# A change to a kernel

A Trainium2 kernel in raw Bass. Each change is traced through the code before it is run; then its result is given, and at the end why.

## The inputs

From the reference program:

~~~python
kernel_name = 'mk_xattn_ffn_d1_seqx_r4_4ab581'
~~~

The reference program's inputs, by name, type and shape:

~~~text
x: float32 [64, 128, 256]
ctx_1024: float32 [64, 128, 256]
L0_xattn_Wq: float32 [256, 256]
L0_xattn_bq: float32 [256]
L0_xattn_Wk: float32 [256, 256]
L0_xattn_bk: float32 [256]
L0_xattn_Wv: float32 [256, 256]
L0_xattn_bv: float32 [256]
L0_ffn_Wg: float32 [16, 256]
L0_ffn_W1: float32 [16, 256, 256]
L0_ffn_b1: float32 [16, 256]
L0_ffn_W2: float32 [16, 256, 256]
L0_ffn_b2: float32 [16, 256]
L0_ffn_W3: float32 [16, 256, 256]
L0_ffn_b3: float32 [16, 256]
~~~

## The kernel

This version passes the check below. Parts that the changes do not touch are left out, as marked.

~~~python
from contextlib import ExitStack
import concourse.bass as bass
from concourse import mybir
F32 = mybir.dt.float32
F16 = mybir.dt.float16
I32 = mybir.dt.int32
ALU = mybir.AluOpType
ACT = mybir.ActivationFunctionType
AX_X = mybir.AxisListType.X
P = 128
GB = 4
TB = 2
TS = 4
WS = 32.0
EPS = 1e-5
TOPK, NGRP, TOPG, ROUTE_SCALE = 4, 4, 2, 2.5
NOWHERE = 40000.0
SENTINEL = 9.0
STAGES = 4
def xattn_moe_kernel(nc, x, ctxT, wqkv, qk_bias, bv, wgT, wexpT, b13, b2, out):
    B, S, D = x.shape
    NE = b2.shape[0]
    DC = D // P
    T = B * S
    NB = T // P
    NG = NB // GB
    GT = GB * P
    EG = NE // NGRP
    W13 = 2 * D
    WE = DC * W13 + DC * D
    TR = TB * P
    NT = T * TOPK // TR + NE
    REG = T + TR
    ROW = 2 * D + 4 * NE
    W_AT, TO_AT = D, D + NE
    SCORE_SCALE = 1.0 / (float(D) ** 0.5)
    assert S == P and DC == 2 and NG % 2 == 0 and NG >= 2 * STAGES and NE == NG and NT % TS == 0 and NE == 16
    x_rows = x.rearrange("(g b) s d -> g s b d", b=GB)
    rows_dram = nc.dram_tensor("expert_rows", [NE * REG + TR, ROW // 2], I32).ap()
    x2_dram = nc.dram_tensor("x2_rows", [T, D], F32).ap()
    y_dram = nc.dram_tensor("y_rows", [T * TOPK, D], F32).ap()
    x2_rows = x2_dram.rearrange("(g b s) d -> g s b d", b=GB, s=P)
    with ExitStack() as stack:
        def sb(name, shape, dt=F32):
            return stack.enter_context(nc.sbuf_tensor(name, shape, dt))
        def sem(name):
            return stack.enter_context(nc.semaphore(name))
        banks = [stack.enter_context(nc.psum_tensor(f"bank{i}", [P, 512], F32)) for i in range(8)]
# ... lines 49 to 58 left out
        before = sb("before", [P, P], F16)
# ... lines 60 to 72 left out
        wg_lo = sb("wg_lo", [P, DC, NE], F16)
        stage = sb("stage", [P, 2, WE])
        wexp = sb("wexp", [P, NE, 2, WE], F16)
        b13s = sb("b13s", [P, 2, DC, NE])
        xin = sb("xin", [P, 2, GB, D])
# ... lines 78 to 138 left out
        ends = sb("ends", [1, 5, 2 * NE])
        past = stage[:, :, :].rearrange("p q w -> p (q w)")[0:1, 0:NT * NE].rearrange("p (j e) -> p j e", j=NT)
        spare = x2T[:, :, :, :].rearrange("p h c t -> p (h c t)").bitcast(F32)[0:1, 0:4 * NT].rearrange("p (n j) -> p n j", n=4)
        tile_e, tile_b, tile_r, tile_s = (spare[:, k] for k in range(4))
# ... lines 143 to 153 left out
        CB = 2
        NC = NB // CB
# ... lines 156 to 168 left out
        k_done, k_ok, v_done, v_ok, q_done, q_ok = sem("k_done"), sem("k_ok"), sem("v_done"), sem("v_ok"), sem("q_done"), sem("q_ok")
        e_hi, e_lo = sem("e_hi"), sem("e_lo")
        score_done, smax_ok, nmax_ok, prob_ok = sem("score_done"), sem("smax_ok"), sem("nmax_ok"), sem("prob_ok")
        rinv_ok, p_turned, p_ok, att_done, x2_ok = sem("rinv_ok"), sem("p_turned"), sem("p_ok"), sem("att_done"), sem("x2_ok")
# ... lines 173 to 175 left out
        pad_in, spare_in, table, pad_ok, table_ok = sem("pad_in"), sem("spare_in"), sem("table"), sem("pad_ok"), sem("table_ok")
# ... lines 177 to 185 left out
        SEL_AT, READ_AT, ROUTE_OPS = 18, 30, 33
        ROOT_OPS = 17
        REFINEMENTS = 3
        def wait(eng, s, value):
            if isinstance(value, int) and value <= 0:
                return
            eng.wait_ge(s, value)
        def arrived(eng, sems, g, par, per=16):
            eng.wait_ge(sems[par], per * (g // 2 + 1) if isinstance(g, int) else (per // 2) * (g - par) + per)
        def settled(eng, sems, g, par, per=16):
            if isinstance(g, int):
                wait(eng, sems[par], per * (g // 2))
            else:
                eng.wait_ge(sems[par], (per // 2) * (g - par))
        def pipeline(eng, step):
            def run(t, odd):
                def at(s, f):
                    if not isinstance(t, int) or 0 <= t - s < NG:
                        f(t - s, (odd + s) % 2)
                step(at, t)
            for t in range(-1, STAGES):
                run(t, t % 2)
            with eng.Fori(STAGES // 2, NG // 2 - 1) as i:
                run(2 * i, 0)
                run(2 * i + 1, 1)
            for t in range(NG - 2, NG + STAGES - 1):
                run(t, t % 2)
        def tiles(eng, body, first=True, last=False, with_experts=True):
            rounds = []
            def round_(j0):
                if with_experts:
                    regs = [eng.alloc_register(f"expert{n}_{len(rounds)}") for n in range(2 * TS)]
                    rounds.append(j0)
                    eng.load(regs, tile_exp[0:1, bass.ds(j0, 2 * TS)])
                    experts = [eng.snap(reg, donate=True, min_val=0, max_val=NE - 1) for reg in regs]
                for k in range(TS):
                    body(j0 + k, k, (lambda n, k=k: experts[TS + k - n]) if with_experts else None)
# ... lines 223 to 228 left out
        def tile_arrived(eng, j, slot):
            eng.wait_ge(t_in[slot], 16 * (j // TS + 1) if isinstance(j, int) else (16 // TS) * (j - slot) + 16)
        block = stack.enter_context(nc.Block())
        @block.sync
        def _(sp):
# ... lines 234 to 238 left out
            def load(g, par):
                wait(sp, c_lo, DC * (g - 1))
                sp.dma_start(cin[:, par], ctxT[g]).then_inc(c_in[par], 16)
                wait(sp, xn_ok, g - 1)
                sp.dma_start(xin[:, par], x_rows[g]).then_inc(x_in[par], 16)
                wait(sp, e_lo, g - 1)
                sp.dma_start(stage[:, par], wexpT[g]).then_inc(e_in[par], 16)
                if isinstance(g, int) and g == 1:
                    sp.wait_ge(setup_ok, 1)
                    for b in range(TB):
                        sp.dma_start(rows_dram[NE * REG + b * P:NE * REG + (b + 1) * P, :], pad_row[:, :].bitcast(I32)).then_inc(spare_in, 16)
            def load_again(g, par):
                settled(sp, x2_out, g, par)
                wait(sp, x2n_ok, GB * (g - 1))
                sp.dma_start(x2[:, par], x_rows[g]).then_inc(x_again[par], 16)
            def store(g, par):
                sp.wait_ge(x2_ok, GB * (g + 1))
                sp.dma_start(x2_rows[g], x2[:, par]).then_inc(x2_out[par], 16)
            def step(at, t):
                at(-1, load)
                at(0, load_again)
                at(1, store)
            pipeline(sp, step)
            sp.wait_ge(pad_ok, 1)
            for e in range(NE):
                row = sp.value_load(pad_to[0:1, e:e + 1], min_val=0, max_val=NE * REG)
                sp.dma_start(rows_dram[bass.ds(row, TR), :].rearrange("(b p) w -> p b w", p=P),
                             pad_row[:, :].bitcast(I32).rearrange("p (a w) -> p a w", a=1).broadcast_to([P, TB, ROW // 2])).then_inc(pad_in, 16)
            for par in range(2):
                sp.wait_ge(x2_out[par], 16 * NG // 2)
            sp.wait_ge(table_ok, 1)
            sp.wait_ge(spare_in, 16 * TB)
            sp.wait_ge(pad_in, 16 * NE)
            for par in range(2):
                sp.wait_ge(rows_out[par], 16 * GB * TOPK * NG // 2)
            def load_tile(j, slot, _):
                row = sp.value_load(tile_row[0:1, bass.ds(j + TS, 1)], min_val=0, max_val=NE * REG)
                wait(sp, t_turned, j - TS + 1)
                wait(sp, wt_ok, j - TS + 1)
                sp.dma_start(tin_i[:, slot], rows_dram[bass.ds(row, TR), :].rearrange("(b p) w -> p b w", p=P)).then_inc(t_in[slot], 16)
            tiles(sp, load_tile, with_experts=False)
            def load_sum(n, par):
                if isinstance(n, int) and n == 0:
                    for k in range(2):
                        sp.wait_ge(y_out[k], 16 * TB * NT // 2)
                wait(sp, part_ok, n - 1)
                sp.dma_start(y4[par].rearrange("p b k d -> p b (k d)"), y_dram[bass.ds(n * (CB * P * TOPK), CB * P * TOPK), :]
                             .rearrange("(b p k) d -> p b (k d)", b=CB, k=TOPK)).then_inc(y_in[par], 16)
                wait(sp, res_ok, n - 1)
                sp.dma_start(x2r[:, par], x2_dram[bass.ds(n * (CB * P), CB * P), :].rearrange("(b p) d -> p b d", p=P)).then_inc(x2_in[par], 16)
            for n in range(2):
                load_sum(n, n)
            with sp.Fori(1, NC // 2) as i:
                load_sum(2 * i, 0)
                load_sum(2 * i + 1, 1)
        @block.gpsimd
        def _(pool):
            n = [0]
            def const(ins):
                n[0] += 1
                ins.then_inc(const_ok, 1)
            pad_f = pad_row[:, :].bitcast(F32)
            const(pool.memset(ident[:, :], 0.0))
            const(pool.memset(before[:, :], 1.0))
            const(pool.memset(lower[:, :, :], 1.0))
            const(pool.memset(ones16[:, :], 1.0))
            const(pool.memset(half[:, :], -0.5))
            const(pool.memset(pad_f[:, 0:TO_AT], 0.0))
            const(pool.iota(pad_f[:, TO_AT:TO_AT + NE], [[0, NE]], base=int(NOWHERE), channel_multiplier=1,
                            allow_small_or_imprecise_dtypes=True))
            const(pool.iota(first_row[:, :], [[1, NE]], base=0, channel_multiplier=0, allow_small_or_imprecise_dtypes=True))
            const(pool.iota(token4[:, :], [[TOPK * P, NB]], base=-1, channel_multiplier=TOPK, allow_small_or_imprecise_dtypes=True))
            const(pool.iota(tile_no[:, :], [[1, NT]], base=0, channel_multiplier=0, allow_small_or_imprecise_dtypes=True))
            pool.wait_ge(const_ok, n[0])
            const(pool.affine_select(out=ident[:, :], in_=ident[:, :], compare_op=ALU.not_equal, fill=1.0, base=0,
                                     pattern=[[-1, P]], channel_multiplier=1))
            const(pool.affine_select(out=before[:, :], in_=before[:, :], compare_op=ALU.is_gt, fill=0.0, base=0,
                                     pattern=[[1, P]], channel_multiplier=-1))
            const(pool.affine_select(out=lower[:, :, :], in_=lower[:, :, :], compare_op=ALU.is_gt, fill=0.0, base=0,
                                     pattern=[[1, NGRP], [-1, NGRP]], channel_multiplier=0))
            const(pool.tensor_scalar(first_row[:, :], first_row[:, :], float(REG), 1.0, ALU.mult, ALU.add))
            pool.wait_ge(const_ok, n[0])
            pool.tensor_copy(ident16[:, :], ident[:, :]).then_inc(setup_ok, 1)
            def carry(k):
                wait(pool, carried, k)
                pool.tensor_tensor(pool_carrier[:, :], half[:, 0:1], half[:, 1:2], ALU.add).then_inc(carried, 1)
            def scatter(g, par):
                pool.wait_ge(route, ROUTE_OPS * (g + 1))
                pool.wait_ge(row_lo, g + 1)
                carry(g)
                for b in range(GB):
                    for k in range(TOPK):
                        pool.indirect_dma_start(rows_dram, bass.IndirectOffsetOnAxis(ap=row_at[:, par, b, k:k + 1], axis=0),
                                                rows_i[:, par, b], None).then_inc(rows_out[par], 16)
            def step(at, t):
                at(3, scatter)
            pipeline(pool, step)
            def send(j, slot, _):
                par = slot % 2
                pool.wait_ge(to_ok, j + 1)
                pool.wait_ge(yw_ok, TB * (j + 1))
                carry(j + NG)
                for b in range(TB):
                    pool.indirect_dma_start(y_dram, bass.IndirectOffsetOnAxis(ap=y_to[:, par, b:b + 1], axis=0),
                                            yw[:, par, b], None, bounds_check=T * TOPK - 1, oob_is_err=False).then_inc(y_out[par], 16)
            tiles(pool, send, first=False, with_experts=False)
            for par in range(2):
                pool.wait_ge(y_out[par], 16 * TB * NT // 2)
        @block.scalar
        def _(act):
            act.wait_ge(small_in, 16 * 5)
            act.mul(whi[:, :, :, :], wraw, WS).then_inc(w_ok, 1)
            act.mul(wg_hi[:, :, :], wg_raw[:, :, :], WS).then_inc(w_ok, 1)
            act.mul(bv_row[:, 0], bv_raw, WS).then_inc(w_ok, 1)
            def norm(g, par):
                act.wait_ge(root_ok, ROOT_OPS * (g + 1))
                wait(act, x_turned, DC * g)
                for b in range(GB):
                    last = act.activation(xn[:, b], xin[:, par, b], ACT.Identity, bias=shift[:, b:b + 1],
                                          scale=root[:, REFINEMENTS, b:b + 1])
                last.then_inc(xn_ok, 1)
            def norm2(g, par):
                act.wait_ge(root_ok, ROOT_OPS * (g + 3))
                wait(act, row_lo, g)
                for b in range(GB):
                    act.activation(x2n[:, b], x2[:, par, b], ACT.Identity, bias=shift[:, GB + b:GB + b + 1],
                                   scale=root[:, REFINEMENTS, GB + b:GB + b + 1]).then_inc(x2n_ok, 1)
            def values(g, par):
                for c in range(2):
                    act.wait_ge(v_done, 2 * g + c + 1)
                    wait(act, att_done, 2 * (g - 1))
                    act.mul(vv[:, par, 2 * c:2 * c + 2], ps_proj[c][:, :].rearrange("p (b f) -> p b f", b=2), 1.0 / WS).then_inc(v_ok, 1)
            def split_c(g, par):
                arrived(act, c_in, g, par)
                for c in range(DC):
                    wait(act, v_done, 2 * g)
                    act.copy(cT[:, 0, c], cin[:, par, c]).then_inc(c_hi, 1)
            def split_e(g, par):
                arrived(act, e_in, g, par)
                act.mul(wexp[:, bass.ds(g, 1), 0, :].rearrange("p a w -> p (a w)"), stage[:, par], WS).then_inc(e_hi, 1)
            def split_x(g, par):
                for c in range(DC):
                    act.wait_ge(x_turned, DC * g + c + 1)
                    wait(act, q_done, DC * g)
                    act.copy(xT[:, 0, c], ps_turn[c][:, :]).then_inc(x_hi, 1)
            def keys(g, par):
                for c in range(DC):
                    act.wait_ge(k_done, DC * g + c + 1)
                    wait(act, score_done, g - 1)
                    act.activation(kT[:, par, c], ps_proj[c][:, :], ACT.Identity, bias=qkb[:, 1, c:c + 1], scale=1.0 / WS).then_inc(k_ok, 1)
            def queries(g, par):
                for c in range(DC):
                    act.wait_ge(q_done, DC * g + c + 1)
                    act.activation(qT[:, par, c], ps_proj[c][:, :], ACT.Identity, bias=qkb[:, 0, c:c + 1], scale=1.0 / WS).then_inc(q_ok, 1)
            def exponentials(g, par):
                act.wait_ge(nmax_ok, g + 1)
                wait(act, p_turned, g)
                wait(act, rinv_ok, g)
                for b in range(GB):
                    act.activation(prob[:, b], ps_score[:, b * P:(b + 1) * P], ACT.Exp, bias=nmax[:, b:b + 1],
                                   scale=SCORE_SCALE, accum_out=psums[:, b:b + 1]).then_inc(prob_ok, 1)
            def copy_p(g, par):
                act.wait_ge(p_turned, g + 1)
                wait(act, att_done, 2 * g)
                act.copy(pT[:, :, :], ps_prob[:, :].rearrange("p (b q) -> p b q", b=GB)).then_inc(p_ok, 1)
            def row_halves(g, par):
                act.wait_ge(x2n_ok, GB * (g + 1))
                settled(act, rows_out, g, par, 16 * GB * TOPK)
                act.copy(rows[:, par, :, 0:D], x2n[:, :, :]).then_inc(row_hi, 1)
            def copy_x2T(g, par):
                for h in range(2):
                    act.wait_ge(x2_turned, 2 * g + h + 1)
                    wait(act, gate_done, g)
                    act.copy(x2T[:, :, :, h * 2 * P:(h + 1) * 2 * P],
                             ps_turn[h][:, :].bitcast(F16).rearrange("p (h c t) -> p h c t", h=2, c=DC)).then_inc(x2T_ok, 1)
            def gate(g, par):
                act.wait_ge(gate_done, g + 1)
                wait(act, route, ROUTE_OPS * (g - 1) + SEL_AT)
                act.activation(gexp[:, :, :], ps_prob[:, 0:GB * NE].rearrange("p (b e) -> p b e", b=GB), ACT.Exp,
                               scale=-1.0 / WS).then_inc(gexp_ok, 1)
            def step(at, t):
                at(1, exponentials)
                at(0, keys)
                at(1, copy_p)
                at(0, norm)
                at(0, split_x)
                at(0, values)
                at(2, norm2)
                at(2, row_halves)
                at(0, queries)
                at(2, copy_x2T)
                at(-1, split_c)
                at(2, gate)
                at(-1, split_e)
            pipeline(act, step)
            act.wait_ge(score_done, NG)
            act.wait_ge(att_done, 2 * NG)
            act.dma_start(b2all.rearrange("p e d -> p (e d)"),
                          b2.rearrange("(a e) d -> a (e d)", a=1).broadcast_to([P, NE * D])).then_inc(b2_ok, 16)
            act.wait_ge(b2_ok, 16)
            act.mul(b2all, b2all, WS * WS).then_inc(b2_scaled, 1)
            act.wait_ge(table_ok, 1)
            def hidden(j, slot, e):
                par = slot % 2
                act.wait_ge(h_done, j + 1)
                wait(act, hid_ok, DC * (j - 1))
                for c in range(DC):
                    act.activation(silu[:, par, c], ps_h1[par][:, c * TR:(c + 1) * TR], ACT.Silu,
                                   bias=b13s[:, 0, c, bass.ds(e, 1)], scale=1.0 / WS).then_inc(silu_ok, 1)
            def copy_wt(j, slot, e):
                tile_arrived(act, j, slot)
                wait(act, yw_ok, TB * (j - 1))
                wait(act, to_ok, j - 1)
                act.copy(wt[:, slot % 2], tin_f[:, slot, :, W_AT:W_AT + 2 * NE].rearrange("p b (s e) -> p b s e", e=NE)
                         [:, :, :, bass.ds(e, 1)].rearrange("p b s a -> p b (s a)")).then_inc(wt_ok, 1)
            def high(j, slot):
                act.wait_ge(hid_ok, DC * (j + 1))
                wait(act, y_done, j - 1)
                act.copy(hT[:, slot % 2, 0], hid[:, slot % 2]).then_inc(h_hi, 1)
            def weigh(j, par):
                act.wait_ge(wt_ok, j + 1)
                act.wait_ge(ysum_ok, j + 1)
                settled(act, y_out, j, par, 16 * TB)
                for b in range(TB):
                    act.mul(yw[:, par, b], ysum[:, par, b], wt[:, par, b, 0:1]).then_inc(yw_ok, 1)
            def tile_step(j, slot, expert):
                hidden(j, slot, expert(0))
                if not isinstance(j, int) or j >= 2:
                    weigh(j - 2, slot % 2)
                copy_wt(j, slot, expert(0))
                high(j, slot)
# ... lines 470 to 472 left out
            def store(n, par):
                act.wait_ge(res_ok, n + 1)
                act.dma_start(out.rearrange("b s d -> (b s) d")[bass.ds(n * (CB * P), CB * P), :].rearrange("(b p) d -> p b d", p=P),
                              res[:, par]).then_inc(res_out[par], 16)
            with act.Fori(0, NC // 2) as i:
# ... lines 478 to 482 left out
        def _(dve):
# ... lines 484 to 490 left out
            dve.wait_ge(w_ok, 4)
            dve.tensor_scalar(b13s[:, 1], b13s[:, 1], WS, None, ALU.mult).then_inc(w_ok, 1)
            for lo, raw, hi in ((wlo[:, :, :, :].rearrange("p n c f -> p (n c f)"), wraw.rearrange("p n c f -> p (n c f)"),
                                 whi[:, :, :, :].rearrange("p n c f -> p (n c f)")),
                                (wg_lo[:, :, :].rearrange("p c e -> p (c e)"), wg_raw[:, :, :].rearrange("p c e -> p (c e)"),
                                 wg_hi[:, :, :].rearrange("p c e -> p (c e)")),
                                (bv_row[:, 1], bv_raw, bv_row[:, 0])):
                dve.scalar_tensor_tensor(out=lo, in0=raw, scalar=WS, in1=hi, op0=ALU.mult, op1=ALU.subtract).then_inc(w_ok, 1)
            dve.wait_ge(setup_ok, 1)
            dve.tensor_copy(next_row[:, :], first_row[:, :]).then_inc(w_ok, 1)
            def stats(g, par):
                arrived(dve, x_in, g, par)
                for b in range(GB):
                    dve.bn_stats(stat[:, b], xin[:, par, b]).then_inc(stat_ok, 1)
            def stats2(g, par):
                dve.wait_ge(x2_ok, GB * (g + 1))
                for b in range(GB):
                    dve.bn_stats(stat[:, GB + b], x2[:, par, b]).then_inc(stat2_ok, 1)
            def inverse_deviations(t):
                ops = [0]
                def seq(ins):
                    ops[0] += 1
                    ins.then_inc(root_ok, 1)
                def settle():
                    dve.wait_ge(root_ok, ROOT_OPS * (t + 1) + ops[0])
                if not isinstance(t, int) or t + 1 < NG:
                    dve.wait_ge(stat_ok, GB * (t + 2))
                if not isinstance(t, int) or t >= 1:
                    dve.wait_ge(stat2_ok, GB * t)
                wait(dve, xn_ok, t + 1 if not isinstance(t, int) else min(t + 1, NG))
                wait(dve, x2n_ok, GB * (t - 1))
                seq(dve.tensor_tensor(dif[:, :], stat[:, :, 1], stat[:, :, 4], ALU.subtract))
                seq(dve.scalar_tensor_tensor(out=both[:, :], in0=stat[:, :, 2], scalar=EPS * D, in1=stat[:, :, 5],
                                             op0=ALU.add, op1=ALU.add))
                yield
                settle()
                seq(dve.scalar_tensor_tensor(out=mean[:, :], in0=dif[:, :], scalar=0.5, in1=stat[:, :, 4], op0=ALU.mult, op1=ALU.add))
                seq(dve.scalar_tensor_tensor(out=sq[:, :], in0=dif[:, :], scalar=0.25, in1=dif[:, :], op0=ALU.mult, op1=ALU.mult))
                yield
                settle()
                seq(dve.scalar_tensor_tensor(out=veps[:, :], in0=both[:, :], scalar=1.0 / D, in1=sq[:, :], op0=ALU.mult, op1=ALU.add))
                yield
                settle()
                seq(dve.tensor_scalar(root_i[:, 4], veps_i, 1, None, ALU.arith_shift_right))
                yield
                settle()
                seq(dve.tensor_scalar(root_i[:, 0], root_i[:, 4], -1.0, float(0x5F3759DF), ALU.mult, ALU.add))
                for k in range(REFINEMENTS):
                    yield
                    settle()
                    seq(dve.scalar_tensor_tensor(out=square[:, :], in0=root[:, k], scalar=-0.5, in1=root[:, k], op0=ALU.mult, op1=ALU.mult))
                    yield
                    settle()
                    seq(dve.tensor_tensor(slope[:, :], square[:, :], veps[:, :], ALU.mult))
                    yield
                    settle()
                    seq(dve.scalar_tensor_tensor(out=root[:, k + 1], in0=slope[:, :], scalar=1.5, in1=root[:, k], op0=ALU.add, op1=ALU.mult))
                yield
                settle()
                seq(dve.scalar_tensor_tensor(out=shift[:, :], in0=mean[:, :], scalar=-1.0, in1=root[:, REFINEMENTS], op0=ALU.mult, op1=ALU.mult))
                assert ops[0] == ROOT_OPS, ops[0]
            def split_c(g, par):
                for c in range(DC):
                    dve.wait_ge(c_hi, DC * g + c + 1)
                    dve.tensor_tensor(cT[:, 1, c], cin[:, par, c], cT[:, 0, c], ALU.subtract).then_inc(c_lo, 1)
            def split_x(g, par):
                for c in range(DC):
                    dve.wait_ge(x_hi, DC * g + c + 1)
                    dve.tensor_tensor(xT[:, 1, c], ps_turn[c][:, :], xT[:, 0, c], ALU.subtract).then_inc(x_lo, 1)
            def split_e(g, par):
                dve.wait_ge(e_hi, g + 1)
                dve.scalar_tensor_tensor(out=wexp[:, bass.ds(g, 1), 1, :].rearrange("p a w -> p (a w)"), in0=stage[:, par], scalar=WS,
                                         in1=wexp[:, bass.ds(g, 1), 0, :].rearrange("p a w -> p (a w)"),
                                         op0=ALU.mult, op1=ALU.subtract).then_inc(e_lo, 1)
            def maxima(g, par):
                dve.wait_ge(score_done, g + 1)
                dve.tensor_reduce(smax[:, :], ps_score[:, :].rearrange("p (b k) -> p b k", b=GB), AX_X, ALU.max).then_inc(smax_ok, 1)
                dve.wait_ge(smax_ok, g + 1)
                wait(dve, prob_ok, GB * g)
                dve.tensor_scalar(nmax[:, :], smax[:, :], -SCORE_SCALE, None, ALU.mult).then_inc(nmax_ok, 1)
            def residual(g, par):
                dve.wait_ge(prob_ok, GB * (g + 1))
                dve.reciprocal(rinv[:, :], psums[:, :]).then_inc(rinv_ok, 1)
                dve.wait_ge(rinv_ok, g + 1)
                arrived(dve, x_again, g, par)
                for b in range(GB):
                    dve.wait_ge(att_done, 2 * g + b // 2 + 1)
                    dve.scalar_tensor_tensor(out=x2[:, par, b], in0=ps_att[b // 2][:, (b % 2) * D:(b % 2 + 1) * D],
                                             scalar=rinv[:, b:b + 1], in1=x2[:, par, b],
                                             op0=ALU.mult, op1=ALU.add).then_inc(x2_ok, 1)
            def row_halves(g, par):
                dve.wait_ge(row_hi, g + 1)
                dve.tensor_tensor(rows[:, par, :, D:2 * D], x2n[:, :, :], rows[:, par, :, 0:D], ALU.subtract).then_inc(row_lo, 1)
            n = [0]
            def seq(ins):
                n[0] += 1
                return ins.then_inc(route, 1)
            def settle(g):
                dve.wait_ge(route, ROUTE_OPS * g + n[0])
            def choose(g, par):
                n[0] = 0
                dve.wait_ge(gexp_ok, g + 1)
                seq(dve.tensor_scalar(gden[:, :, :], gexp[:, :, :], 1.0, None, ALU.add))
                yield
                settle(g)
                seq(dve.reciprocal(sig[:, :, :], gden[:, :, :]))
                yield
                settle(g)
                seq(dve.tensor_reduce(gmax[:, :, :], sig[:, :, :].rearrange("p b (g e) -> p b g e", g=NGRP), AX_X, ALU.max))
                yield
                settle(g)
                mine = gmax[:, :, :].rearrange("p b (g a) -> p b g a", a=1).broadcast_to([P, GB, NGRP, NGRP])
                other = gmax[:, :, :].rearrange("p b (a h) -> p b a h", a=1).broadcast_to([P, GB, NGRP, NGRP])
                seq(dve.tensor_tensor(g_gt[:, :, :, :], other, mine, ALU.is_gt))
                seq(dve.tensor_tensor(g_eq[:, :, :, :], other, mine, ALU.is_equal))
                yield
                settle(g)
                low = lower[:, :, :].rearrange("p g (a h) -> p a g h", a=1).broadcast_to([P, GB, NGRP, NGRP])
                seq(dve.tensor_tensor(g_tie[:, :, :, :], g_eq[:, :, :, :], low, ALU.mult))
                yield
                settle(g)
                seq(dve.tensor_tensor(g_beat[:, :, :, :], g_tie[:, :, :, :], g_gt[:, :, :, :], ALU.add))
                yield
                settle(g)
                seq(dve.tensor_reduce(g_rank[:, :, :], g_beat[:, :, :, :], AX_X, ALU.add))
                yield
                settle(g)
                seq(dve.tensor_scalar(g_keep[:, :, :], g_rank[:, :, :], float(TOPG), None, ALU.is_lt))
                seq(dve.tensor_scalar(g_drop[:, :, :], g_rank[:, :, :], float(TOPG), -1.0, ALU.is_ge, ALU.mult))
                yield
                settle(g)
                def spread(t):
                    return t[:, :, :].rearrange("p b (g a) -> p b g a", a=1).broadcast_to([P, GB, NGRP, EG])
                seq(dve.tensor_tensor(s_keep[:, :, :].rearrange("p b (g e) -> p b g e", g=NGRP),
                                      sig[:, :, :].rearrange("p b (g e) -> p b g e", g=NGRP), spread(g_keep), ALU.mult))
                yield
                settle(g)
                seq(dve.tensor_tensor(cand[:, :, 0:NE].rearrange("p b (g e) -> p b g e", g=NGRP),
                                      s_keep[:, :, :].rearrange("p b (g e) -> p b g e", g=NGRP), spread(g_drop), ALU.add))
                yield
                settle(g)
                seq(dve.memset(carrier[:, :], 0.0))
                for b in range(GB):
                    last = dve.max(top[:, b], cand[:, b, 0:NE])
                seq(last)
                yield
                settle(g)
                seq(dve.tensor_copy(want[:, :, 0:TOPK], top[:, :, 0:TOPK]))
                yield
                settle(g)
                seq(dve.memset(carrier[:, :], 0.0))
                for b in range(GB):
                    last = dve.match_replace(left[:, b], want[:, b], cand[:, b], -2.0 * SENTINEL)
                seq(last)
                yield
                settle(g)
                seq(dve.tensor_scalar(sel[:, :, 0:NE], left[:, :, 0:NE], -SENTINEL, None, ALU.is_lt))
                assert n[0] == SEL_AT, n[0]
                yield
                settle(g)
                seq(dve.tensor_tensor(wsel[:, :, :], sig[:, :, :], sel[:, :, 0:NE], ALU.mult))
                seq(dve.tensor_tensor(suffix[:, 0, :, 0:NE], sel[:, :, 0:NE], sel[:, :, 1:NE + 1], ALU.add))
                yield
                settle(g)
                seq(dve.tensor_reduce(wsum[:, :], wsel[:, :, :], AX_X, ALU.add))
                for k in range(1, 4):
                    seq(dve.tensor_tensor(suffix[:, k, :, 0:NE], suffix[:, k - 1, :, 0:NE],
                                          suffix[:, k - 1, :, 2 ** k:NE + 2 ** k], ALU.add))
                    yield
                    settle(g)
                    if k == 1:
                        seq(dve.reciprocal(winv[:, :], wsum[:, :]))
                seq(dve.scalar_tensor_tensor(out=rows_f[:, par, :, W_AT:W_AT + NE], in0=wsel[:, :, :], scalar=ROUTE_SCALE / (WS * WS),
                                             in1=winv[:, :].rearrange("p (b a) -> p b a", a=1).broadcast_to([P, GB, NE]),
                                             op0=ALU.mult, op1=ALU.mult))
                seq(dve.tensor_tensor(rows_f[:, par, :, TO_AT:TO_AT + NE], suffix[:, 3, :, 0:NE],
                                      token4[:, bass.ds(g * GB, GB)].rearrange("p (b a) -> p b a", a=1).broadcast_to([P, GB, NE]),
                                      ALU.add))
            def place(g, par):
                dve.wait_ge(rank_done, g + 1)
                seq(dve.tensor_tensor(rankb[:, :, :], ps_rank.rearrange("p (b e) -> p b e", b=GB),
                                      next_row[:, :].rearrange("p (a e) -> p a e", a=1).broadcast_to([P, GB, NE]), ALU.add))
                settle(g)
                seq(dve.tensor_tensor(key[:, :, :], rankb[:, :, :], sel[:, :, 0:NE], ALU.mult))
                seq(dve.tensor_tensor(next_row[:, :], next_row[:, :], ps_total, ALU.add))
                assert n[0] == READ_AT, n[0]
                settle(g)
                seq(dve.memset(carrier[:, :], 0.0))
                for b in range(GB):
                    last = dve.max(top_key[:, b], key[:, b])
                seq(last)
                settle(g)
                settled(dve, rows_out, g, par, 16 * GB * TOPK)
                seq(dve.tensor_scalar(row_at[:, par], top_key[:, :, 0:TOPK], -1.0, None, ALU.add))
                assert n[0] == ROUTE_OPS, n[0]
            def alternate(*chains):
                chains = list(chains)
                while chains:
                    chains = [chain for chain in chains if next(chain, chain) is not chain]
            def step(at, t):
                at(0, split_e)
                at(3, place)
                at(0, split_x)
                at(2, row_halves)
                at(-1, stats)
                at(1, residual)
                at(1, stats2)
                at(-1, split_c)
                at(0, maxima)
                chains = []
                if not isinstance(t, int) or t <= NG:
                    chains.append(inverse_deviations(t))
                at(2, lambda g, par: chains.append(choose(g, par)))
                alternate(*chains)
            pipeline(dve, step)
            n[0] = 0
            def tab(ins):
                n[0] += 1
                ins.then_inc(table, 1)
                dve.wait_ge(table, n[0])
            dve.wait_ge(route, ROUTE_OPS * NG)
            dve.tensor_scalar(pad_to[:, :], next_row[0:1, :], -1.0, None, ALU.add).then_inc(pad_ok, 1)
            tab(dve.tensor_tensor(cnt[:, :], next_row[0:1, :], first_row[0:1, :], ALU.subtract))
            tab(dve.tensor_scalar(cnt_i[:, :], cnt[:, :], float(TR - 1), None, ALU.add))
            tab(dve.tensor_scalar(tiles_i[:, :], cnt_i[:, :], TR.bit_length() - 1, None, ALU.arith_shift_right))
            tab(dve.tensor_copy(tiles_f[:, :], tiles_i[:, :]))
            tab(dve.tensor_copy(ends[:, 0, NE:2 * NE], tiles_f[:, :]))
            for k in range(4):
                tab(dve.tensor_tensor(ends[:, k + 1, NE:2 * NE], ends[:, k, NE:2 * NE],
                                      ends[:, k, NE - 2 ** k:2 * NE - 2 ** k], ALU.add))
            tab(dve.tensor_tensor(past[:, :, :], tile_no[:, :].rearrange("p (j a) -> p j a", a=1).broadcast_to([1, NT, NE]),
                                  ends[:, 4, NE:2 * NE].rearrange("p (a e) -> p a e", a=1).broadcast_to([1, NT, NE]), ALU.is_ge))
            tab(dve.tensor_reduce(tile_e, past[:, :, :], AX_X, ALU.add))
            tab(dve.tensor_tensor(past[:, :, :], past[:, :, :],
                                  tiles_f[:, :].rearrange("p (a e) -> p a e", a=1).broadcast_to([1, NT, NE]), ALU.mult))
            tab(dve.tensor_reduce(tile_b, past[:, :, :], AX_X, ALU.add))
            tab(dve.tensor_tensor(tile_r, tile_no[:, :], tile_b, ALU.subtract))
            tab(dve.tensor_scalar(tile_s, tile_e, float(REG), None, ALU.mult))
            tab(dve.scalar_tensor_tensor(out=tile_b, in0=tile_r, scalar=float(TR), in1=tile_s, op0=ALU.mult, op1=ALU.add))
            tab(dve.tensor_scalar(tile_row[:, TS:TS + NT], tile_b, float(NE * REG), None, ALU.min))
            tab(dve.memset(tile_exp[:, 0:TS], 0))
            dve.tensor_scalar(tile_exp[:, TS:TS + NT], tile_e, float(NE - 1), None, ALU.min).then_inc(table_ok, 1)
            dve.wait_ge(table_ok, 1)
            dve.wait_ge(b2_scaled, 1)
            def copy_xt(j, par):
                dve.wait_ge(t_turned, j + 1)
                wait(dve, h_done, j - 1)
                dve.tensor_copy(xt[:, par], ps_xt[par][:, :].bitcast(F16).rearrange("p (h c t) -> p h c t", h=2, c=DC)).then_inc(xt_ok, 1)
            def hidden(j, par, e):
                for c in range(DC):
                    dve.wait_ge(silu_ok, DC * j + c + 1)
                    if c == 0:
                        wait(dve, h_hi, j - 1)
                    dve.scalar_tensor_tensor(out=hid[:, par, c], in0=ps_h3[par][:, c * TR:(c + 1) * TR],
                                             scalar=b13s[:, 1, c, bass.ds(e, 1)], in1=silu[:, par, c],
                                             op0=ALU.add, op1=ALU.mult).then_inc(hid_ok, 1)
            def low_half(j, par):
                dve.wait_ge(h_hi, j + 1)
                dve.tensor_tensor(hT[:, par, 1], hid[:, par], hT[:, par, 0], ALU.subtract).then_inc(h_lo, 1)
            def results(j, par, e):
                dve.wait_ge(y_done, j + 1)
                wait(dve, yw_ok, TB * (j - 1))
                dve.tensor_tensor(ysum[:, par], ps_y[par][:, :].rearrange("p (b d) -> p b d", b=TB),
                                  b2all[:, bass.ds(e, 1), :].broadcast_to([P, TB, D]), ALU.add).then_inc(ysum_ok, 1)
                dve.wait_ge(wt_ok, j + 1)
                settled(dve, y_out, j, par, 16 * TB)
                dve.tensor_copy(y_to[:, par], wt[:, par, :, 1]).then_inc(to_ok, 1)
            def tile_step(j, slot, expert):
                par = slot % 2
                done = not isinstance(j, int) or j >= 2
                if not isinstance(j, int) or j >= 1:
                    low_half(j - 1, 1 - par)
                if not isinstance(j, int) or j + 1 < NT:
                    copy_xt(j + 1, 1 - par)
                if done:
                    results(j - 2, par, expert(2))
                hidden(j, par, expert(0))
            copy_xt(0, 0)
            tiles(dve, tile_step, last=True)
            low_half(NT - 1, 1)
            for j in (NT - 2, NT - 1):
                results(j, j % 2, dve.value_load(tile_exp[0:1, j + TS:j + TS + 1], min_val=0, max_val=NE - 1))
            def last_sum(n, par):
                arrived(dve, y_in, n, par)
                wait(dve, part1_ok, n)
                dve.tensor_tensor(part, y4[par][:, :, 0:2], y4[par][:, :, 2:4], ALU.add).then_inc(part_ok, 1)
                dve.wait_ge(part_ok, n + 1)
                wait(dve, res_ok, n)
                dve.tensor_tensor(part1, part[:, :, 0, :], part[:, :, 1, :], ALU.add).then_inc(part1_ok, 1)
                dve.wait_ge(part1_ok, n + 1)
                arrived(dve, x2_in, n, par)
                settled(dve, res_out, n, par)
                dve.tensor_tensor(res[:, par], part1, x2r[:, par], ALU.add).then_inc(res_ok, 1)
# ... lines 784 to 789 left out
        def _(pe):
            pe.wait_ge(setup_ok, 1)
            pe.wait_ge(w_ok, 9)
            PASSES = ((0, 0), (0, 1), (1, 0))
            W = (whi, wlo)
            G = (wg_hi, wg_lo)
            def product(out_ap, pairs):
                for k, (lhs, rhs) in enumerate(pairs):
                    last = pe.matmul(out_ap, lhs, rhs, start=(k == 0), stop=(k == len(pairs) - 1))
                return last
            def scores(g, par):
                pe.wait_ge(q_ok, DC * (g + 1))
                pe.wait_ge(k_ok, DC * (g + 1))
                wait(pe, prob_ok, GB * g)
                wait(pe, route, ROUTE_OPS * (g - 3) + READ_AT)
                for b in range(GB):
                    t = slice(b * P, (b + 1) * P)
                    last = product(ps_score[:, t], [(qT[:, par, c, t], kT[:, par, c, t]) for c in range(DC)])
                last.then_inc(score_done, 1)
            def turn_p(g, par):
                pe.wait_ge(prob_ok, GB * (g + 1))
                wait(pe, p_ok, g)
                wait(pe, gexp_ok, g - 1)
                for b in range(GB):
                    last = pe.transpose(ps_prob[:, b * P:(b + 1) * P], prob[:, b], ident[:, :])
                last.then_inc(p_turned, 1)
            def attend(g, par):
                pe.wait_ge(p_ok, g + 1)
                pe.wait_ge(v_ok, 2 * (g + 1))
                wait(pe, x2_ok, GB * g)
                for b in range(GB):
                    last = product(ps_att[b // 2][:, (b % 2) * D:(b % 2 + 1) * D], [(pT[:, b], vv[:, par, b])])
                    if b % 2:
                        last.then_inc(att_done, 1)
            def turn_x2(g, par):
                pe.wait_ge(row_hi, g + 1)
                pe.wait_ge(row_lo, g + 1)
                for h in range(2):
                    wait(pe, x_lo, DC * (g + 2) + h + 1 if not isinstance(g, int) else min(DC * (g + 2) + h + 1, DC * NG))
                    v = ps_turn[h][:, :].bitcast(F16).rearrange("p (h c t) -> p h c t", h=2, c=DC)
                    for b in range(2):
                        for a in range(2):
                            for c in range(DC):
                                last = pe.transpose(v[:, a, c, b * P:(b + 1) * P],
                                                    rows[:, par, 2 * h + b, a * D + c * P:a * D + (c + 1) * P], ident16[:, :])
                    last.then_inc(x2_turned, 1)
            def gate(g, par):
                pe.wait_ge(x2T_ok, 2 * (g + 1))
                wait(pe, p_ok, g + 2 if not isinstance(g, int) else min(g + 2, NG))
                for b in range(GB):
                    last = product(ps_prob[:, b * NE:(b + 1) * NE],
                                   [(x2T[:, a, c, b * P:(b + 1) * P], G[w][:, c]) for c in range(DC) for a, w in PASSES])
                last.then_inc(gate_done, 1)
            def turn_x(g, par):
                pe.wait_ge(xn_ok, g + 1)
                for c in range(DC):
                    wait(pe, x2T_ok, 2 * (g - 3) + c + 1)
                    wait(pe, x_lo, DC * (g - 1) + c + 1)
                    for b in range(GB):
                        last = pe.transpose(ps_turn[c][:, b * P:(b + 1) * P], xn[:, b, c * P:(c + 1) * P], ident[:, :])
                    last.then_inc(x_turned, 1)
            def project_k(g, par):
                for f in range(DC):
                    pe.wait_ge(c_lo, DC * (g + 1))
                    wait(pe, q_ok, DC * (g - 1) + f + 1)
                    product(ps_proj[f][:, :], [(W[w][:, 1, c, f * P:(f + 1) * P], cT[:, a, c])
                                               for c in range(DC) for a, w in PASSES]).then_inc(k_done, 1)
            def project_v(g, par):
                for h in range(2):
                    pe.wait_ge(k_ok, DC * g + h + 1)
                    for b in (2 * h, 2 * h + 1):
                        last = product(ps_proj[h][:, (b % 2) * D:(b % 2 + 1) * D],
                                       [(cT[:, a, c, b * P:(b + 1) * P], W[w][:, 2, c]) for c in range(DC) for a, w in PASSES]
                                       + [(ones16[0:1, :], bv_row[:, w]) for w in range(2)])
                    last.then_inc(v_done, 1)
            def project_q(g, par):
                pe.wait_ge(x_lo, DC * (g + 1))
                for f in range(DC):
                    pe.wait_ge(v_ok, 2 * g + f + 1)
                    product(ps_proj[f][:, :], [(W[w][:, 0, c, f * P:(f + 1) * P], xT[:, a, c])
                                               for c in range(DC) for a, w in PASSES]).then_inc(q_done, 1)
            def ranks(g, par):
                pe.wait_ge(route, ROUTE_OPS * g + SEL_AT)
                wait(pe, prob_ok, GB * (g + 3) if not isinstance(g, int) else GB * min(g + 3, NG))
                pe.matmul(ps_rank, before[:, :], sel[:, :, 0:NE], start=True, stop=False, skip_group_check=True)
                for b in range(GB - 1):
                    pe.matmul(ps_rank[:, (b + 1) * NE:], ones16[:, :], sel[:, b:b + 1, 0:NE].broadcast_to([P, GB - 1 - b, NE]),
                              start=False, stop=(b == GB - 2), skip_group_check=True)
                for b in range(GB):
                    last = pe.matmul(ps_total, ones16[:, :], sel[:, b, 0:NE], start=(b == 0), stop=(b == GB - 1), skip_group_check=True)
                last.then_inc(rank_done, 1)
            def step(at, t):
                at(0, project_k)
                at(1, turn_p)
                at(0, project_v)
                at(0, turn_x)
                at(3, ranks)
                at(1, attend)
                at(0, project_q)
                at(2, turn_x2)
                at(0, scores)
                at(2, gate)
            pipeline(pe, step)
            pe.wait_ge(table_ok, 1)
            def turn_tile(j, slot):
                par = slot % 2
                tile_arrived(pe, j, slot)
                wait(pe, xt_ok, j - 1)
                v = ps_xt[par][:, :].bitcast(F16).rearrange("p (h c t) -> p h c t", h=2, c=DC)
                for a in range(2):
                    for c in range(DC):
                        for b in range(TB):
                            last = pe.transpose(v[:, a, c, b * P:(b + 1) * P], tin[:, slot, b, a * D + c * P:a * D + (c + 1) * P], ident16[:, :])
                last.then_inc(t_turned, 1)
            def up(j, par, e):
                pe.wait_ge(xt_ok, j + 1)
                wait(pe, hid_ok, DC * (j - 1))
                for m, bank in enumerate((ps_h1[par], ps_h3[par])):
                    for i in range(DC):
                        at = m * D + i * P
                        last = product(bank[:, i * TR:(i + 1) * TR],
                                       [(wexp[:, bass.ds(e, 1), w, c * W13 + at:c * W13 + at + P].rearrange("p a f -> p (a f)"), xt[:, par, a, c])
                                        for c in range(DC) for a, w in PASSES])
                last.then_inc(h_done, 1)
            def down(j, par, e):
                pe.wait_ge(h_hi, j + 1)
                pe.wait_ge(h_lo, j + 1)
                wait(pe, ysum_ok, j - 1)
                for b in range(TB):
                    last = product(ps_y[par][:, b * D:(b + 1) * D],
                                   [(hT[:, par, a, c, b * P:(b + 1) * P],
                                     wexp[:, bass.ds(e, 1), w, DC * W13 + c * D:DC * W13 + (c + 1) * D].rearrange("p a f -> p (a f)"))
                                    for c in range(DC) for a, w in PASSES])
                last.then_inc(y_done, 1)
            def tile_step(j, slot, expert):
                if not isinstance(j, int) or j + 1 < NT:
                    turn_tile(j + 1, (slot + 1) % TS)
                up(j, slot % 2, expert(0))
                if not isinstance(j, int) or j:
                    down(j - 1, (slot + 1) % 2, expert(1))
# ... lines 930 to 932 left out
_OUTS = [((64, 128, 256), 'float32')]
def kernel(**inputs):
# ... lines 935 to 939 left out
    E, D = a['L0_ffn_Wg'].shape
    C = D // P
    def chunks(w):
        w = w.reshape(*w.shape[:-2], C, P, w.shape[-1])
        return _np.swapaxes(w, -3, -2).reshape(*w.shape[:-3], P, C * w.shape[-1])
# ... lines 945 to 959 left out
    for name, v in laid.items():
        v = _np.ascontiguousarray(v)
        arrays[f"in_{name}_dram"] = v
        args.append(nc.dram_tensor(f"in_{name}_dram", v.shape, _mybir.dt.from_np(v.dtype), kind="ExternalInput").ap())
    for i, (shape, dtype) in enumerate(_OUTS):
        dt = _mybir.dt.from_np(_np.dtype(dtype))
        args.append(nc.dram_tensor(f"out_{i}_dram", shape, dt, kind="ExternalOutput").ap())
# ... lines 967 to 971 left out
~~~

## The check

Each version is built for the chip and then run in the instruction-level simulator with its race detector on. The run must end, and the outputs must be finite and agree with the reference within bounds. A version can fail by a data race, a semaphore race, a deadlock, NaN or inf, wrong values, a read of memory that it has not written, or a refusal by the build. The simulator fills memory that was never written with NaN and refuses most reads of bytes that still belong to an earlier tile. The race detector takes semaphore waits and drains, with what follows from them, as order. Queue order serves between TensorE's matmuls and transposes, except in the row-tile case below; on another engine it does not order a compute instruction's write after an earlier compute instruction's read, whatever the distance. It also counts as data races, when nothing orders them, two engines on one PSUM bank and 32-partition quadrant, reads included; two matmuls from different row tiles of one tiling mode into one bank and quadrant; and two Pool instructions in which different Q7 cores both read or both write the same 16 partitions, the cores being counted from each operand's start partition. A wait on an engine's compute instruction covers its earlier compute instructions. Most reads of SBUF or PSUM bytes last written under another tensor's name are refused, padding included.

## Change 1, to the kernel above

~~~diff
--- before.py
+++ after.py
@@ -330,8 +330,13 @@
                     for k in range(TOPK):
                         pool.indirect_dma_start(rows_dram, bass.IndirectOffsetOnAxis(ap=row_at[:, par, b, k:k + 1], axis=0),
                                                 rows_i[:, par, b], None).then_inc(rows_out[par], 16)
+            def split_e(g, par):
+                pool.wait_ge(e_hi, 2 * (g + 1))
+                pool.tensor_tensor(wexp[:, bass.ds(g, 1), 1, :].rearrange("p a w -> p (a w)"), stage[:, par],
+                                   wexp[:, bass.ds(g, 1), 0, :].rearrange("p a w -> p (a w)"), ALU.subtract).then_inc(e_lo, 1)
             def step(at, t):
                 at(3, scatter)
+                at(0, split_e)
             pipeline(pool, step)
             def send(j, slot, _):
                 par = slot % 2
@@ -376,6 +381,7 @@
             def split_e(g, par):
                 arrived(act, e_in, g, par)
                 act.mul(wexp[:, bass.ds(g, 1), 0, :].rearrange("p a w -> p (a w)"), stage[:, par], WS).then_inc(e_hi, 1)
+                act.mul(stage[:, par], stage[:, par], WS).then_inc(e_hi, 1)
             def split_x(g, par):
                 for c in range(DC):
                     act.wait_ge(x_turned, DC * g + c + 1)
@@ -557,11 +563,6 @@
                 for c in range(DC):
                     dve.wait_ge(x_hi, DC * g + c + 1)
                     dve.tensor_tensor(xT[:, 1, c], ps_turn[c][:, :], xT[:, 0, c], ALU.subtract).then_inc(x_lo, 1)
-            def split_e(g, par):
-                dve.wait_ge(e_hi, g + 1)
-                dve.scalar_tensor_tensor(out=wexp[:, bass.ds(g, 1), 1, :].rearrange("p a w -> p (a w)"), in0=stage[:, par], scalar=WS,
-                                         in1=wexp[:, bass.ds(g, 1), 0, :].rearrange("p a w -> p (a w)"),
-                                         op0=ALU.mult, op1=ALU.subtract).then_inc(e_lo, 1)
             def maxima(g, par):
                 dve.wait_ge(score_done, g + 1)
                 dve.tensor_reduce(smax[:, :], ps_score[:, :].rearrange("p (b k) -> p b k", b=GB), AX_X, ALU.max).then_inc(smax_ok, 1)
@@ -688,11 +689,10 @@
                 while chains:
                     chains = [chain for chain in chains if next(chain, chain) is not chain]
             def step(at, t):
-                at(0, split_e)
                 at(3, place)
                 at(0, split_x)
+                at(-1, stats)
                 at(2, row_halves)
-                at(-1, stats)
                 at(1, residual)
                 at(1, stats2)
                 at(-1, split_c)
@@ -708,6 +708,7 @@
                 n[0] += 1
                 ins.then_inc(table, 1)
                 dve.wait_ge(table, n[0])
+            dve.wait_ge(e_lo, NG)
             dve.wait_ge(route, ROUTE_OPS * NG)
             dve.tensor_scalar(pad_to[:, :], next_row[0:1, :], -1.0, None, ALU.add).then_inc(pad_ok, 1)
             tab(dve.tensor_tensor(cnt[:, :], next_row[0:1, :], first_row[0:1, :], ALU.subtract))
~~~

### Trace

1. The diff, in order.
 - Pool gains `split_e`: waits `e_hi >= 2*(g+1)`, reads `stage[:, par]` and the high half of `wexp`, writes the low half, increments `e_lo`. It sits at offset 0, after `scatter`.
 - ACT `split_e` gains a second instruction, which scales `stage[:, par]` in place and increments `e_hi`.
 - DVE loses `split_e`: its wait on `e_hi` and its `e_lo` increment go with it.
 - DVE `step` drops that call, and `stats` moves ahead of `row_halves`.
 - DVE waits `e_lo >= NG` before the routing tables.

2. Pool operands. `stage[:, par]` is [128, WE] F32 in SBUF, and both `wexp` operands are [128, WE] F16 in SBUF. DC=2 and D=256 give WE = 2*512 + 2*256 = 1536, so shapes match. No operand is PSUM, which the Trainium skill's GPSIMD page would forbid. Every operand starts at partition 0, so each Q7 core stays on its own 16 partitions. Legal.

3. Values. Formerly `stage*WS - hi`; now `stage` holds `stage*WS` when Pool subtracts `hi`. WS = 32 is a power of two, so the F32 product is exact apart from extreme exponents. The F16 low half should be the same number.

4. Counts of `e_hi`. Each g adds two: 1 and 2 for g=0, 15 and 16 for g=7, 31 and 32 for g=15 (NG = 16). Pool waits 2, 16, 32. The only other waiter, DVE's `split_e`, is removed. `2*(g+1)` therefore covers both ACT instructions of g.

5. Can SP refill `stage` too early? `wait(sp, e_lo, g - 1)` before load g: for g=2 it needs `e_lo >= 1`, so Pool has finished g=0, which used slot 0; Pool itself waited for both ACT instructions. For g=15 it needs 14, which covers g=13 in slot 1. The DMA refill is closed by that line.

6. Readers after the pipeline. `past` is a view of `stage`, written by DVE; the new `dve.wait_ge(e_lo, NG)` puts it after Pool's sixteenth read. PE reads `wexp` after `pe.wait_ge(table_ok, 1)`, which DVE raises after that wait. Closed for both.

7. Is there a wait cycle through Pool's order? On trip t Pool runs `scatter(t-3)`, then `split_e(t)`. `scatter(t-3)` needs `place(t-3)` on DVE trip t, hence `ranks(t-3)` on PE trip t, hence `prob_ok >= GB*t`, from `exponentials(t-1)`, the first item of ACT trip t. ACT trip t-1 ended with `split_e(t)`, needing load t, which waits `e_lo >= t-1`: Pool's trip t-2. For t=8 that is `e_lo >= 7`, from Pool trip 6. Each link reaches to an earlier trip, so no cycle closes.

8. The moved `stats`. On trip t it waits for x of g=t+1. SP issues that after `xn_ok >= t`, from `norm(t-1)` on ACT trip t-1, and after load t's `e_lo >= t-1`. None of these needs `row_halves(t-2)` of the same DVE trip. `stat` was last read by the previous trip's `inverse_deviations`, whose later `settle()` calls wait for those reads to complete. No deadlock or overwrite here.

9. The two neighbours on ACT. The first, `act.mul(wexp[:, bass.ds(g, 1), 0, :]..., stage[:, par], WS)`, reads all 1536 floats of the slot. The next, `act.mul(stage[:, par], stage[:, par], WS)`, writes those same bytes. Does anything order the write after the earlier read? The first increments `e_hi`, but ACT never waits on `e_hi`; only Pool does. No other wait lies between the lines. The check states that queue order on an engine other than TensorE does not order a write after an earlier read. At g=0 the pair already meets in slot 0, and it recurs on every trip.

10. Could an instruction's own in-place access excuse this? The second's read and write belong to one instruction, as with `act.mul(b2all, b2all, WS * WS)`. The first's read belongs to a different instruction, so that does not help. DVE's `place` shows the needed contrast: `settle(g)` stands between the read of `next_row` and its rewrite.

11. Weighing. Counts, values, refill order and pipeline progress hold. The unordered write of `stage[:, par]` after the preceding ACT read is present on every schedule, from the first trip. The expected failure is a data race reported on `stage` between the two ACT instructions.

Verdict before the run: it fails with a data race (chance of passing: 5 in 100).

### Result

The version passed the check.

## Why change 1 passed

A near version failed with a data race:

~~~text
RaceCondition: Single-core race (core 0)
WRITE(stage) without proper synchronization with prior op READ(stage) which is Pool instruction #257, but this WRITE is only synchronized with Pool instructions through #240.
Prior Instruction I-977 :  PL TensorTensor wait:S[e_hi]>=32 out=[dt.float16@wexp_set+47616:[[49152, 128], [1, 1536]]] in=[dt.float32@stage_set+1536:[[3072, 128], [1, 1536]], dt.float16@wexp_set+46080:[[49152, 128], [1, 1536]]] op=AluOpType.subtract  update:S[e_lo]++1
[cut]
~~~

From that version to this one:

~~~diff
--- before.py
+++ after.py
@@ -709,4 +709,5 @@
                 ins.then_inc(table, 1)
                 dve.wait_ge(table, n[0])
+            dve.wait_ge(e_lo, NG)
             dve.wait_ge(route, ROUTE_OPS * NG)
             dve.tensor_scalar(pad_to[:, :], next_row[0:1, :], -1.0, None, ALU.add).then_inc(pad_ok, 1)
~~~

The place that decides between the two versions is the end of the pipeline. `past` is a view of `stage`, and DVE writes it for the tile table. NT is 8192*4/256 + 16 = 144, so `past` covers 144*16 = 2304 floats and runs past slot 0's 1536 into slot 1, on partition 0.

In the first kernel DVE itself read `stage` in `split_e`, and its own `route` wait before the tables covers that earlier DVE instruction. Once the read moves to Pool, `dve.wait_ge(e_lo, NG)` must cover it. Pool's last subtract, g=15, raises `e_lo` to 16, so `past` follows it. `table_ok` then carries the order to PE's reads of `wexp`.

The near version lacks only that line. Its message names a WRITE of `stage` against Pool's TensorTensor with `wait:S[e_hi]>=32`, the g=15 subtract, reading `stage_set+1536`, slot 1. The writer is not printed; it is likely the first write of `past`.

The in-place ACT scaling was not reported in either run. Likely reason: the second `act.mul` itself reads each `stage` element, with the same access pattern as the first, before overwriting it. No printed message confirms how the detector treats this, and the check's wording grants no such exception.

On a chip. No chip run of this version is shown, and a pass in the simulator leaves that open.

The trace in hindsight. Step 9 went wrong: it took `act.mul(stage[:, par], stage[:, par], WS)` after the high-half `act.mul` as a race on every trip. It applied the check's sentence on a write after an earlier read, and step 10 then dismissed the in-place form because the first read belongs to another instruction.

What went untested is that both instructions read the same bytes with one access pattern, so the writer's own read stands between the first read and the write. The printed pair shows that shape, but not how the detector counts it; step 11's "present on every schedule" was too strong. The `place` contrast in step 10 decides nothing: `next_row` is also updated in place, but the `settle(g)` before it is needed anyway, since `key` reads the new `rankb`.

Step 6 found the decisive wait correctly. Steps 2, 4 and 5 recount correctly. Step 7's counts hold, but its last sentence is too broad: `place(t-3)`, `ranks(t-3)` and `exponentials(t-1)` all run on trip t, and the chain goes back only through ACT's trip t-1 and load t, which is enough for its conclusion. Step 8 leaves out load's `c_lo` wait; for g=t+1 it needs `split_c(t-1)` from DVE trip t-2, so its conclusion stands.

To carry over. When a read moves from one engine to another, check every later reuse of that buffer under a view name, since the old engine's own waits no longer cover the read. Treat a same-engine in-place rewrite straight after a read of the same pattern as a doubtful race, not a certain one.
